# Three gated group-norm layers, then a two-way column convolution scan

A Trainium2 kernel in raw Bass, and a series of changes to it. Each change is traced through the code, then its result is given.

The kernel first takes the mean, variance and maximum of every image and channel plane, with VectorE and ScalarE dividing the images of each channel tile between them for the mean and variance, and VectorE taking every maximum. Three layers then normalise these statistics by group, find a median by a threshold search over transposed copies in PSUM, and fold a sigmoid gate into one scale and one shift per plane. After that a scan runs forward and back over 32 columns: TensorE multiplies the column state by split weights, ScalarE adds the bias, and VectorE adds the activated result to the next column. GpSimd builds masks and the low weight halves, and the sync queue moves columns in and out. Scratch tiles share bytes with the scan's state tiles, and semaphores, including `dve_link` between VectorE's own instructions, order the accesses to them.

## The inputs

The reference program's inputs, by name, type and shape:

~~~text
x: float32 [4, 1024, 32, 32]
L0_conv_cfc_w: float32 [1024, 3]
L0_conv_bn_w: float32 [1024]
L0_conv_bn_b: float32 [1024]
L1_conv_cfc_w: float32 [1024, 3]
L1_conv_bn_w: float32 [1024]
L1_conv_bn_b: float32 [1024]
L2_conv_cfc_w: float32 [1024, 3]
L2_conv_bn_w: float32 [1024]
L2_conv_bn_b: float32 [1024]
L3_conv_conv_w: float32 [1024, 1024, 1, 9]
L3_conv_conv_b: float32 [1024]
L3_conv_prelu_a: float32 []
~~~

## The kernel

This version passes the check below.

~~~python
import concourse.bass as bass
from concourse import mybir
from contextlib import ExitStack
import itertools
def gated_norm_and_column_scan_kernel(nc, x_cols, w_t, gate_params, conv_bias, prelu_slope, out_cols):
    fp32 = mybir.dt.float32
    fp32r = mybir.dt.float32r
    bf16 = mybir.dt.bfloat16
    i32 = mybir.dt.int32
    ALU = mybir.AluOpType
    ACT = mybir.ActivationFunctionType
    AX = mybir.AxisListType
    P, CT, COLS, NH = x_cols.shape
    N = 4
    H = NH // N
    C = CT * P
    PIX = H * COLS
    LAYERS = gate_params.shape[1]
    GROUP = C // 32
    NSTAT = 3
    MEDIAN_RANK = C * NSTAT // 2 - 1
    GN_EPS = 1e-5
    BN_DIV = 1.0 / (1.0 + 1e-5) ** 0.5
    HALF = C // 2
    STEPS = 2 * (COLS - 1)
    SEARCH_LO, SEARCH_WIDTH = -149 / 256, 2.0
    MARKS = P // N
    CELLS = [32, 32, 32, 32, 16]
    ROUNDS = len(CELLS)
    STEP = [SEARCH_WIDTH / 32 ** (k + 1) for k in range(ROUNDS - 1)]
    STEP.append(STEP[-1] / CELLS[-1])
    VALUES = NSTAT * CT
    SPREAD = VALUES * P
    ACT_SHARE = SPREAD // 2
    BIG = 1e30
    COPY_COL = COLS - 4
    WARM_UPS = 11
    ctx = ExitStack()
    with ctx:
        def sb(name, shape, dt=fp32):
            return ctx.enter_context(nc.sbuf_tensor(name, shape, dt))
        def pb(name, shape, dt=fp32):
            return ctx.enter_context(nc.psum_tensor(name, shape, dt))
        def sem(name):
            return ctx.enter_context(nc.semaphore(name))
        x_sb = sb("x_sb", [P, CT, COLS, NH])
        w_hi = sb("w_hi", [P, CT, C], fp32r)
        landing = ExitStack()
        w_raw = landing.enter_context(nc.sbuf_tensor("w_raw", [P, CT, C], fp32))
        landing.close()
        w_lo = sb("w_lo", [P, CT, C], fp32r)
        stage = sb("stage", [P, CT * NH])
        ident = sb("ident", [P, P])
        a_scale = sb("a_scale", [P, N, CT])
        a_shift = sb("a_shift", [P, N, CT])
        g_scale = sb("g_scale", [P, N, CT])
        g_shift = sb("g_shift", [P, N, CT])
        bias = sb("bias", [P, CT])
        neg_bias = sb("neg_bias", [P, CT])
        slope = sb("slope", [P, 1])
        neg_slope = sb("neg_slope", [P, 1])
        scratch = ExitStack()
        def tmp(name, shape, dt=fp32):
            return scratch.enter_context(nc.sbuf_tensor(name, shape, dt))
        bn_parts = tmp("bn_parts", [P, CT, N, 2, 6])
        mean_div = tmp("mean_div", [P, N, CT])
        mean_var = tmp("mean_var", [P, N, CT, 2])
        stat = tmp("stat", [P, N, NSTAT, CT])
        unit = tmp("unit", [P, N, NSTAT, CT])
        tall = tmp("tall", [P, N, NSTAT, CT])
        cube = tmp("cube", [P, N, NSTAT + 1, CT])
        below_flags = tmp("below_flags", [P, SPREAD - ACT_SHARE], mybir.dt.uint8)
        params = tmp("params", [P, LAYERS, NSTAT + 2, CT])
        group_ones = tmp("group_ones", [P, P])
        ones_bf = tmp("ones_bf", [P, P], bf16)
        ones = tmp("ones", [P, P])
        blocks_bf = tmp("blocks_bf", [P, P], bf16)
        places = tmp("places", [P, N])
        tick = tmp("tick", [P, 1])
        thr = tmp("thr", [P, ROUNDS])
        advance = tmp("advance", [P, ROUNDS])
        base = tmp("base", [P, ROUNDS + 1])
        last_step = tmp("last_step", [P, N])
        lo_by_image = tmp("lo_by_image", [P, N])
        below = tmp("below", [P, ROUNDS])
        balance = tmp("balance", [P, ROUNDS])
        excess = tmp("excess", [P, 1])
        under = tmp("under", [P, 1], bf16)
        under_steps = tmp("under_steps", [P, 2, N], bf16)
        spread = tmp("spread", [P, 2, N, VALUES])
        tops = tmp("tops", [P, 2 * N])
        middle = tmp("middle", [2 * N, 1])
        fold = tmp("fold", [2 * N, N])
        halves = tmp("halves", [2 * N, N])
        rstd = tmp("rstd", [P, 2, N, CT])
        var = tmp("var", [P, 2, N, CT])
        t1 = tmp("t1", [P, 2, N, CT])
        t2 = tmp("t2", [P, 2, N, CT])
        gate = tmp("gate", [P, N, CT])
        grow = tmp("grow", [P, N, CT])
        pull = tmp("pull", [P, N, CT])
        scaled = tmp("scaled", [P, N, CT])
        scratch.close()
        s_hi = sb("s_hi", [P, CT, NH], fp32r)
        s_lo = sb("s_lo", [P, CT, NH], fp32r)
        act_buf = sb("act_buf", [P, HALF])
        spreading = ExitStack()
        ps_values = spreading.enter_context(nc.psum_tensor("ps_values", [P, SPREAD], fp32))
        spreading.close()
        ps_prods = pb("ps_prods", [P, 2 * HALF])
        ps_prod = [ps_prods[:, c * HALF:(c + 1) * HALF] for c in range(2)]
        ps_turns = pb("ps_turns", [P, 2 * 512])
        ps_turn = [ps_turns[:, r * 512:(r + 1) * 512] for r in range(2)]
        ps_below = pb("ps_below", [P, 2 * 512])
        ps_group = pb("ps_group", [P, 512])
        ps_means = ps_group[:, 0:N * CT]
        ps_cell = ps_group[:, 64:65]
        ps_floors = ps_group[:, 128:128 + 2 * N]
        ps_second = pb("ps_second", [P, 512])
        ps_var = ps_second[:, 0:N * CT]
        ps_mid = ps_second[:, 64:64 + P]
        ps_med = ps_second[:, 256:256 + N]
        ps_warm = ps_below[:, 0:512]
        x_loaded = [[sem(f"x_loaded{ct}_{b}") for b in range(2)] for ct in range(CT)]
        act_summed = sem("act_summed")
        act_shift_done = sem("act_shift_done")
        params_loaded = sem("params_loaded")
        folded = sem("folded")
        masks_started = sem("masks_started")
        masks_ready = sem("masks_ready")
        w_loaded = [sem(f"w_loaded{ct}") for ct in range(CT)]
        w_hi_done = sem("w_hi_done")
        w_lo_done = sem("w_lo_done")
        dve_link = sem("dve_link")
        max_taken = sem("max_taken")
        halves_taken = sem("halves_taken")
        means_asked = sem("means_asked")
        means_given = sem("means_given")
        vars_asked = sem("vars_asked")
        vars_given = sem("vars_given")
        consts_ready = sem("consts_ready")
        unit_ready = sem("unit_ready")
        dve_copied = sem("dve_copied")
        act_copied = sem("act_copied")
        pool_copied = sem("pool_copied")
        x_back = sem("x_back")
        spread_low = sem("spread_low")
        spread_high = sem("spread_high")
        thr_ready = sem("thr_ready")
        base_ready = sem("base_ready")
        lo_ready = sem("lo_ready")
        act_counted = sem("act_counted")
        below_ready = sem("below_ready")
        under_ready = sem("under_ready")
        cells_counted = sem("cells_counted")
        floors_ready = sem("floors_ready")
        tops_ready = sem("tops_ready")
        tops_turned = sem("tops_turned")
        median_ready = sem("median_ready")
        median_spread = sem("median_spread")
        logits_ready = sem("logits_ready")
        gates_ready = sem("gates_ready")
        product_done = sem("product_done")
        raw_copied = sem("raw_copied")
        transposed = sem("transposed")
        biased = sem("biased")
        negated = sem("negated")
        above_added = sem("above_added")
        column_added = sem("column_added")
        hi_written = sem("hi_written")
        state_ready = sem("state_ready")
        a_state_read = sem("a_state_read")
        norm_scaled = sem("norm_scaled")
        norm_ready = sem("norm_ready")
        x_again = sem("x_again")
        gates_folded = sem("gates_folded")
        spare_scaled = sem("spare_scaled")
        spare_ready = sem("spare_ready")
        out_scaled = sem("out_scaled")
        out_shifted = sem("out_shifted")
        out_ready = sem("out_ready")
        out_stored = sem("out_stored")
        block = ctx.enter_context(nc.Block())
        W_LOADS = 2 * CT
        MASKS = 4
        CONSTS = 4 + ROUNDS - 1
        def w_half(tile, h):
            return tile[:, h // 2, (h % 2) * HALF:(h % 2 + 1) * HALF]
        def over_rows(v, cts=CT):
            return v[:, :, :].rearrange("p n c -> p c n").unsqueeze(3).broadcast_to([P, cts, N, H])
        def column(w, ct0=0, cts=CT):
            return x_sb[:, ct0:ct0 + cts, bass.ds(w, 1), :].rearrange("p c w m -> p c (w m)")
        def by_image(col):
            return col.rearrange("p c (n h) -> p c n h", n=N)
        waste = [t[:, :].rearrange("p (w h) -> p w h", w=COLS) for t in (ps_prods, ps_turns)]
        def vector_images(ct):
            return 1 if ct % 4 == 1 else 2
        act_passes = 1 + sum(2 * (N - vector_images(ct)) for ct in range(CT))
        def copies(k, c0):
            col = x_sb[:, c0:c0 + 4, COPY_COL + k, :].rearrange("p c (n j) -> p c n j", n=N)
            each = unit[:, :, k, c0:c0 + 4].rearrange("p n c -> p c n").unsqueeze(3).broadcast_to([P, 4, N, MARKS])
            return col, each
        discard = [stage[:, b * 512:(b + 1) * 512].bitcast(bf16).rearrange("p (w h) -> p w h", w=COLS) for b in range(2)]
        act_signs = stage[:, 0:ACT_SHARE // 2].bitcast(bf16)
        stage_col = stage[:, :].rearrange("p (c m) -> p c m", c=CT)
        spare_col = column(COLS - 1)
        @block.sync
        def _(sp):
            for ct in range(CT):
                for b in range(2):
                    cols = slice(b * COLS // 2, (b + 1) * COLS // 2)
                    sp.dma_start(x_sb[:, ct, cols, :], x_cols[:, ct, cols, :]).then_inc(x_loaded[ct][b], 16)
            for ct in range(CT):
                sp.dma_start(w_raw[:, ct, :], w_t[:, ct, :]).then_inc(w_loaded[ct], 16)
            sp.wait_ge(spread_high, LAYERS)
            sp.dma_start(x_sb[:, :, COPY_COL:COLS, :], x_cols[:, :, COPY_COL:COLS, :]).then_inc(x_back, 16)
            sp.wait_ge(median_spread, LAYERS)
            sp.dma_start(stage_col, x_cols[:, :, COLS - 1, :]).then_inc(x_again, 16)
            with sp.Fori(0, COLS - 2) as b:
                w = COLS - 1 - b
                sp.compute_val(w)
                sp.wait_ge(out_ready, b + 1)
                sp.dma_start(stage_col, x_cols[:, :, bass.ds(w - 1, 1), :].rearrange("p c w m -> p c (w m)"))\
                    .then_inc(x_again, 16)
                sp.dma_start(out_cols[bass.ds(w, 1)].rearrange("w p (c m) -> p c (w m)", c=CT), column(w))\
                    .then_inc(out_stored, 16)
            sp.wait_ge(out_stored, (COLS - 2) * 16)
            sp.dma_start(spare_col, x_cols[:, :, 0, :]).then_inc(x_again, 16)
            sp.wait_ge(out_ready, COLS - 1)
            sp.dma_start(out_cols[1].rearrange("p (c m) -> p c m", c=CT), column(1)).then_inc(out_stored, 16)
            for c in range(2):
                half = slice(4 * c, 4 * c + 4)
                sp.wait_ge(out_ready, COLS + c)
                sp.dma_start(out_cols[0].rearrange("p (c m) -> p c m", c=CT)[:, half, :], column(0, 4 * c, 4))\
                    .then_inc(out_stored, 16)
            sp.wait_ge(out_stored, (COLS + 1) * 16)
        @block.gpsimd
        def _(pool):
            pool.memset(ident[:, :], 0.0).then_inc(masks_started, 1)
            pool.memset(group_ones[:, :], 1.0 / GROUP).then_inc(masks_started, 1)
            pool.memset(ones_bf[:, :], 1.0).then_inc(masks_ready, 1)
            pool.memset(ones[:, :], 1.0).then_inc(masks_ready, 1)
            pool.wait_ge(masks_started, 2)
            pool.affine_select(out=ident[:, :], in_=ident[:, :], compare_op=ALU.not_equal, fill=1.0,
                               base=0, pattern=[[-1, P]], channel_multiplier=1).then_inc(masks_ready, 1)
            quads = P // GROUP
            by_group = group_ones[:, :].rearrange("p (q c) -> p q c", q=quads)
            pool.affine_select(out=by_group, in_=by_group, compare_op=ALU.is_ge, fill=0.0,
                               base=0, pattern=[[-GROUP, quads], [0, GROUP]], channel_multiplier=1)\
                .then_inc(masks_started, 1)
            pool.wait_ge(masks_started, 3)
            pool.affine_select(out=by_group, in_=by_group, compare_op=ALU.is_ge, fill=0.0,
                               base=GROUP - 1, pattern=[[GROUP, quads], [0, GROUP]], channel_multiplier=-1)\
                .then_inc(masks_ready, 1)
            pool.wait_ge(masks_ready, MASKS)
            pool.tensor_scalar(blocks_bf[:, :], group_ones[:, :], float(GROUP), 0.0, ALU.mult, ALU.add)\
                .then_inc(consts_ready, 1)
            image_of = group_ones[:, :].rearrange("p (n j) -> p n j", n=N)[:, :, 0]
            pool.tensor_scalar(last_step[:, :], image_of, GROUP * STEP[-1], 0.0, ALU.mult, ALU.add)\
                .then_inc(consts_ready, 1)
            pool.iota(places[:, :], [[-MARKS, N]], base=1, channel_multiplier=1,
                      allow_small_or_imprecise_dtypes=True).then_inc(masks_started, 1)
            pool.wait_ge(masks_started, 4)
            pool.tensor_tensor(places[:, :], places[:, :], image_of, ALU.mult).then_inc(masks_started, 1)
            pool.wait_ge(masks_started, 5)
            pool.tensor_tensor(places[:, 0:2], places[:, 0:2], places[:, 2:4], ALU.add).then_inc(masks_started, 1)
            pool.wait_ge(masks_started, 6)
            pool.tensor_tensor(places[:, 0:1], places[:, 0:1], places[:, 1:2], ALU.add).then_inc(masks_started, 1)
            pool.wait_ge(masks_started, 7)
            pool.tensor_scalar(tick[:, :], places[:, 0:1], float(GROUP), 0.0, ALU.mult, ALU.add).then_inc(masks_started, 1)
            pool.wait_ge(masks_started, 8)
            pool.tensor_scalar(thr[:, 0:1], tick[:, :], STEP[0], SEARCH_LO, ALU.mult, ALU.add)\
                .then_inc(consts_ready, 1)
            pool.tensor_scalar(base[:, 1:2], tick[:, :], STEP[1], SEARCH_LO, ALU.mult, ALU.add)\
                .then_inc(consts_ready, 1)
            for k in range(1, ROUNDS):
                step_on = STEP[k + 1] - STEP[k] if k < ROUNDS - 1 else -STEP[k]
                pool.tensor_scalar(advance[:, k:k + 1], tick[:, :], step_on, 0.0, ALU.mult, ALU.add)\
                    .then_inc(consts_ready, 1)
            pool.wait_ge(params_loaded, 48)
            pool.tensor_scalar(neg_bias[:, :], bias[:, :], -1.0, 0.0, ALU.mult, ALU.add).then_inc(folded, 1)
            pool.tensor_scalar(neg_slope[:, :], slope[:, :], -1.0, 0.0, ALU.mult, ALU.add).then_inc(folded, 1)
            for layer in range(LAYERS):
                pool.tensor_scalar(params[:, layer, NSTAT, :], params[:, layer, NSTAT, :], BN_DIV, 0.0,
                                   ALU.mult, ALU.add).then_inc(folded, 1)
                pool.wait_ge(folded, 2 * layer + 3)
                pool.tensor_tensor(params[:, layer, 0:NSTAT, :], params[:, layer, 0:NSTAT, :],
                                   params[:, layer, NSTAT, :].unsqueeze(1).broadcast_to([P, NSTAT, CT]),
                                   ALU.mult).then_inc(folded, 1)
            pool.wait_ge(consts_ready, CONSTS)
            w_halves = iter(range(W_LOADS))
            def split_low():
                for h in itertools.islice(w_halves, 1):
                    pool.wait_ge(w_hi_done, h // 2 + 1)
                    pool.tensor_tensor(w_half(w_lo, h), w_half(w_raw, h), w_half(w_hi, h).bitcast(fp32), ALU.subtract)\
                        .then_inc(w_lo_done, 1)
            for layer in range(LAYERS):
                pool.wait_ge(unit_ready, 2 * layer + 2)
                pool.tensor_copy(*copies(2, 4)).then_inc(pool_copied, 1)
                pool.wait_ge(spread_high, layer + 1)
                if layer > 0:
                    split_low()
                split_low()
                for k in range(1, ROUNDS):
                    pool.wait_ge(thr_ready, layer * (ROUNDS - 1) + k)
                    pool.tensor_tensor(base[:, k + 1:k + 2], thr[:, k:k + 1], advance[:, k:k + 1], ALU.add)\
                        .then_inc(base_ready, 1)
                    if k == ROUNDS - 1:
                        pool.wait_ge(base_ready, (layer + 1) * (ROUNDS - 1))
                        firsts = ident[:, :].rearrange("p (n j) -> p n j", n=N)[:, :, 0]
                        pool.tensor_scalar(lo_by_image[:, :], firsts, base[:, ROUNDS:ROUNDS + 1], 0.0, ALU.mult, ALU.add)\
                            .then_inc(lo_ready, 1)
                    split_low()
            pool.wait_ge(gates_folded, 1)
            pool.wait_ge(x_again, COLS * 16)
            pool.tensor_tensor(by_image(spare_col), by_image(spare_col), over_rows(a_scale), ALU.mult)\
                .then_inc(spare_scaled, 1)
            pool.wait_ge(spare_scaled, 1)
            pool.tensor_tensor(by_image(spare_col), by_image(spare_col), over_rows(a_shift), ALU.add)\
                .then_inc(spare_ready, 1)
        @block.scalar
        def _(act):
            act.dma_start(params[:, :, :, :], gate_params).then_inc(params_loaded, 16)
            act.dma_start(bias[:, :], conv_bias).then_inc(params_loaded, 16)
            act.dma_start(slope[:, :], prelu_slope.partition_broadcast(P)).then_inc(params_loaded, 16)
            act.wait_ge(masks_ready, 2)
            act.activation(ps_prods[0:2 * N, 0:1], ones[0:2 * N, 0:1], ACT.Sigmoid).then_inc(act_summed, 1)
            passes = 1
            def plane_sum(n, ct, func, out, **affine):
                nonlocal passes
                if passes >= 2:
                    act.wait_ge(act_summed, passes - 1)
                act.activation(waste[passes % 2], x_sb[:, ct, :, n * H:(n + 1) * H], func,
                               accum_out=out, **affine).then_inc(act_summed, 1)
                passes += 1
            for ct in range(CT):
                for b in range(2):
                    act.wait_ge(x_loaded[ct][b], 16)
                mine = range(vector_images(ct), N)
                for n in mine:
                    plane_sum(n, ct, ACT.Copy, mean_var[:, n, ct, 0:1], scale=1.0 / PIX)
                act.wait_ge(act_summed, passes)
                act.activation(mean_div[:, mine[0]:N, ct], mean_var[:, mine[0]:N, ct, 0], ACT.Copy,
                               scale=-PIX ** -0.5).then_inc(act_shift_done, 1)
                act.wait_ge(act_shift_done, ct + 1)
                for n in mine:
                    plane_sum(n, ct, ACT.Square, mean_var[:, n, ct, 1:2], scale=PIX ** -0.5,
                              bias=mean_div[:, n, ct:ct + 1])
            w_tiles = iter(range(CT))
            def split_high(count):
                for ct in itertools.islice(w_tiles, count):
                    act.wait_ge(w_loaded[ct], 16)
                    act.activation(w_hi[:, ct, :], w_raw[:, ct, :], ACT.Copy).then_inc(w_hi_done, 1)
            def count_signs(layer, k):
                act.activation(act_signs, ps_values[:, 0:ACT_SHARE], ACT.Sign, bias=thr[:, k:k + 1], scale=-1.0,
                               accum_out=balance[:, k:k + 1]).then_inc(act_counted, 1)
            split_high(3)
            act.wait_ge(consts_ready, CONSTS)
            for layer in range(LAYERS):
                act.wait_ge(unit_ready, 2 * layer + 1)
                for c0 in (0, 4):
                    act.activation(*copies(0, c0), ACT.Copy).then_inc(act_copied, 1)
                act.wait_ge(unit_ready, 2 * layer + 2)
                act.activation(*copies(2, 0), ACT.Copy).then_inc(act_copied, 1)
                act.wait_ge(spread_low, layer + 1)
                if layer > 0:
                    act.wait_ge(act_counted, layer * ROUNDS)
                count_signs(layer, 0)
                for k in range(1, ROUNDS):
                    act.wait_ge(thr_ready, layer * (ROUNDS - 1) + k)
                    act.wait_ge(act_counted, layer * ROUNDS + k)
                    count_signs(layer, k)
                act.wait_ge(logits_ready, layer + 1)
                act.activation(gate[:, :, :], gate[:, :, :], ACT.Sigmoid).then_inc(gates_ready, 1)
                split_high(3)
            act.wait_ge(params_loaded, 48)
            act.wait_ge(folded, 2)
            with act.Fori(0, STEPS) as i:
                for c in range(2):
                    act.wait_ge(product_done, i * 2 + (c + 1))
                    for r in range(2):
                        half = slice(r * 256, r * 256 + 256)
                        act.wait_ge(column_added, i * 4 + (2 * c + r + 3))
                        act.activation(act_buf[:, half], ps_prod[c][:, half], ACT.Copy).then_inc(raw_copied, 1)
                    for r in range(2):
                        act.wait_ge(transposed, i * 4 + (2 * c + r + 1))
                        for j in range(2):
                            ct = 4 * c + 2 * r + j
                            last = act.activation(act_buf[:, (2 * r + j) * P:(2 * r + j + 1) * P],
                                                  ps_turn[r][:, j * P:(j + 1) * P], ACT.Identity,
                                                  bias=bias[:, ct:ct + 1])
                        last.then_inc(biased, 1)
                        for j in range(2):
                            ct = 4 * c + 2 * r + j
                            last = act.activation(ps_below[:, r * 512 + j * P:r * 512 + (j + 1) * P],
                                                  ps_turn[r][:, j * P:(j + 1) * P], ACT.Relu,
                                                  bias=neg_bias[:, ct:ct + 1], scale=-1.0)
                        last.then_inc(negated, 1)
        @block.tensor
        def _(pe):
            pe.wait_ge(masks_ready, MASKS)
            pe.wait_ge(consts_ready, CONSTS)
            def keep_warm(count, bank):
                for _ in range(count):
                    pe.matmul(bank[:, :], ones_bf[:, :], ones_bf[:, :].unsqueeze(1).broadcast_to([P, 4, P]), start=True, stop=True)
            pe.wait_ge(act_summed, act_passes - 4)
            keep_warm(10, ps_warm)
            for layer in range(LAYERS + 1):
                pe.wait_ge(means_asked, layer + 1)
                pe.matmul(ps_means, group_ones[:, :], stat[:, :, 0, :], start=True, stop=True)\
                    .then_inc(means_given, 1)
                keep_warm(1, ps_warm)
                pe.wait_ge(vars_asked, layer + 1)
                pe.matmul(ps_var, group_ones[:, :], t1[:, 0, :, :].rearrange("p n c -> p (n c)"),
                          start=True, stop=True).then_inc(vars_given, 1)
                if layer == LAYERS:
                    break
                keep_warm(8, ps_warm)
                for s in range(VALUES):
                    k, c = divmod(s, CT)
                    if s == 0:
                        pe.wait_ge(act_copied, 3 * layer + 1)
                    if s == 4:
                        pe.wait_ge(act_copied, 3 * layer + 2)
                    if s == 8:
                        pe.wait_ge(dve_copied, 2 * layer + 1)
                    if s == 12:
                        pe.wait_ge(dve_copied, 2 * layer + 2)
                    if s == 16:
                        pe.wait_ge(act_copied, 3 * layer + 3)
                    if s == 20:
                        pe.wait_ge(pool_copied, layer + 1)
                    last = pe.transpose(ps_values[:, s * P:(s + 1) * P], x_sb[:, c, COPY_COL + k, :], ident[:, :])
                    if s == ACT_SHARE // P - 1:
                        last.then_inc(spread_low, 1)
                last.then_inc(spread_high, 1)
                keep_warm(3, ps_second)
                for k in range(ROUNDS - 1):
                    pe.wait_ge(under_ready, layer * (ROUNDS - 1) + k + 1)
                    pe.matmul(ps_cell, blocks_bf[:, :], under[:, :], start=True, stop=True).then_inc(cells_counted, 1)
                    if k < ROUNDS - 2:
                        keep_warm(4, ps_second)
                pe.wait_ge(lo_ready, layer + 1)
                pe.matmul(ps_floors, ones[:, :], lo_by_image[:, :].unsqueeze(1).broadcast_to([P, 2, N]),
                          start=True, stop=False)
                pe.wait_ge(below_ready, layer + 1)
                pe.matmul(ps_floors, ones_bf[:, :], under_steps[:, :, :].rearrange("p u n -> p (u n)"),
                          start=False, stop=True).then_inc(floors_ready, 1)
                pe.wait_ge(tops_ready, layer + 1)
                pe.matmul(ps_mid[0:2 * N, 0:P], tops[:, :], ident[:, :], start=True, stop=True)\
                    .then_inc(tops_turned, 1)
                pe.wait_ge(median_ready, layer + 1)
                pe.matmul(ps_med, ones[0:2 * N, :], halves[:, :], start=True, stop=True)\
                    .then_inc(median_spread, 1)
                keep_warm(4, ps_warm)
            pe.wait_ge(w_lo_done, W_LOADS)
            for _ in range(WARM_UPS - 3):
                pe.matmul(ps_warm, w_hi[:, 0, 0:P], w_hi[:, 0, 0:HALF], start=True, stop=True)
            pe.matmul(ps_warm, w_hi[:, 0, 0:P], w_hi[:, 0:4, 0:P], start=True, stop=True)
            pe.matmul(ps_warm, w_hi[:, 0, 0:P], w_hi[:, 0, 0:P].unsqueeze(1).broadcast_to([P, 4, P]), start=True, stop=True)
            pe.matmul(ps_warm, w_hi[:, 0, 0:P], w_hi[:, 0, 0:8].unsqueeze(1).broadcast_to([P, 64, 8]), start=True, stop=True)
            pe.matmul(ps_warm, w_hi[:, 0, 0:P], w_hi[:, 0, 1:HALF + 1], start=True, stop=True)
            def unit_products(c, k, between=None):
                w_cols = slice(c * HALF, (c + 1) * HALF)
                pe.matmul(ps_prod[c], s_hi[:, k, :], w_hi[:, k, w_cols], start=(k == 0), stop=False)
                if between:
                    between()
                pe.matmul(ps_prod[c], s_hi[:, k, :], w_lo[:, k, w_cols], start=False, stop=False)
                return pe.matmul(ps_prod[c], s_lo[:, k, :], w_hi[:, k, w_cols],
                                 start=False, stop=(k == CT - 1))
            def turn(r, copies):
                pe.wait_ge(raw_copied, copies)
                for j in range(2):
                    q = 2 * r + j
                    last = pe.transpose(ps_turn[r][:, j * P:(j + 1) * P], act_buf[:, q * P:(q + 1) * P], ident[:, :])
                last.then_inc(transposed, 1)
            def scan_step(i, first):
                for k in range(4):
                    if k % 2 == 0:
                        pe.wait_ge(state_ready, i * 4 + (k // 2 + 1))
                    if k == 1 and not first:
                        unit_products(0, k, lambda: turn(0, i * 4 - 1))
                        turn(1, i * 4)
                    else:
                        unit_products(0, k)
                for k in range(2):
                    unit_products(1, k)
                for k in range(4, CT):
                    if k % 2 == 0:
                        pe.wait_ge(state_ready, i * 4 + (k // 2 + 1))
                    last = unit_products(0, k)
                last.then_inc(product_done, 1)
                unit_products(1, 2)
                unit_products(1, 3, lambda: turn(0, i * 4 + 1)).then_inc(a_state_read, 1)
                turn(1, i * 4 + 2)
                for k in range(4, CT):
                    last = unit_products(1, k)
                last.then_inc(product_done, 1)
            scan_step(0, True)
            scan_step(1, False)
            with pe.Fori(2, STEPS, 2) as i:
                scan_step(i, False)
                scan_step(i + 1, False)
            for r in range(2):
                turn(r, 4 * STEPS - 1 + r)
        @block.vector
        def _(dve):
            links = [0]
            def link(ins):
                links[0] += 1
                ins.then_inc(dve_link, 1)
                dve.wait_ge(dve_link, links[0])
            def rsqrt(out, a, u, v):
                link(dve.tensor_scalar(out.bitcast(i32), a.bitcast(i32), -0.5, float(0x5F3759DF), ALU.mult, ALU.add))
                for _ in range(3):
                    link(dve.tensor_tensor(u, out, out, ALU.mult))
                    link(dve.scalar_tensor_tensor(v, u, -0.5, a, ALU.mult, ALU.mult))
                    link(dve.scalar_tensor_tensor(out, v, 1.5, out, ALU.add, ALU.mult))
            group_var, plane_var = var[:, 0, :, :], var[:, 1, :, :]
            group_rstd, plane_rstd = rstd[:, 0, :, :], rstd[:, 1, :, :]
            bn_halves = 0
            for ct in range(CT):
                for b in range(2):
                    dve.wait_ge(x_loaded[ct][b], 16)
                    cols = slice(b * COLS // 2, (b + 1) * COLS // 2)
                    for n in range(vector_images(ct)):
                        dve.bn_stats(bn_parts[:, ct, n, b, :], x_sb[:, ct, cols, n * H:(n + 1) * H])\
                            .then_inc(halves_taken, 1)
                        bn_halves += 1
                    if b == 1:
                        dve.wait_ge(halves_taken, bn_halves)
                        for n in range(vector_images(ct)):
                            dve.bn_aggr(mean_var[:, n, ct, :], bn_parts[:, ct, n, :, :].rearrange("p b s -> p (b s)"))
                        for n in range(N):
                            taken = N * ct + n
                            if taken >= 2:
                                dve.wait_ge(max_taken, taken - 1)
                            dve.tensor_scalar(discard[n % 2], x_sb[:, ct, :, n * H:(n + 1) * H], 1.0, -3e38,
                                              ALU.mult, ALU.max, accum_out=stat[:, n, 1, ct:ct + 1])\
                                .then_inc(max_taken, 1)
            dve.wait_ge(max_taken, N * CT)
            dve.wait_ge(act_summed, act_passes)
            dve.tensor_copy(stat[:, :, 0, :], mean_var[:, :, :, 0]).then_inc(means_asked, 1)
            dve.tensor_scalar(plane_var, mean_var[:, :, :, 1], PIX / (PIX - 1.0), 1e-30, ALU.mult, ALU.max)
            dve.memset(a_scale[:, :, :], 1.0)
            link(dve.memset(a_shift[:, :, :], 0.0))
            dve.wait_ge(masks_ready, MASKS)
            dve.wait_ge(consts_ready, CONSTS)
            dve.wait_ge(params_loaded, 48)
            dve.wait_ge(folded, 2 * LAYERS + 2)
            dve.tensor_tensor(fold[:, :], ident[0:2 * N, 0:N], ident[0:2 * N, N:2 * N], ALU.add)
            def group_norm(layer):
                if layer > 0:
                    dve.tensor_tensor(plane_var, stat[:, :, 2, :], stat[:, :, 2, :], ALU.mult)
                dve.wait_ge(means_given, layer + 1)
                means = ps_means.rearrange("p (n c) -> p n c", n=N)
                link(dve.tensor_tensor(unit[:, :, 0:2, :], stat[:, :, 0:2, :],
                                       means.unsqueeze(2).broadcast_to([P, N, 2, CT]), ALU.subtract))
                link(dve.tensor_tensor(t2[:, 0, :, :], unit[:, :, 0, :], unit[:, :, 0, :], ALU.mult))
                dve.scalar_tensor_tensor(t1[:, 0, :, :], plane_var, (PIX - 1.0) / PIX, t2[:, 0, :, :],
                                         ALU.mult, ALU.add).then_inc(vars_asked, 1)
                if layer > 0:
                    link(dve.tensor_tensor(pull[:, :, :], pull[:, :, :], grow[:, :, :], ALU.mult))
                    dve.tensor_tensor(a_scale[:, :, :], a_scale[:, :, :], scaled[:, :, :], ALU.add)
                    link(dve.tensor_tensor(a_shift[:, :, :], a_shift[:, :, :], pull[:, :, :], ALU.add))
                link(dve.tensor_tensor(pull[:, :, :], a_shift[:, :, :], means, ALU.subtract))
                dve.wait_ge(vars_given, layer + 1)
                link(dve.tensor_scalar(group_var.rearrange("p n c -> p (n c)"), ps_var,
                                       GN_EPS, None, ALU.add))
                if layer > 0:
                    rsqrt(group_rstd, group_var, t1[:, 0, :, :], t2[:, 0, :, :])
                else:
                    both = "p a n c -> p (a n c)"
                    rsqrt(*(t[:, :, :, :].rearrange(both) for t in (rstd, var, t1, t2)))
                    link(dve.tensor_tensor(stat[:, :, 2, :], plane_var, plane_rstd, ALU.mult))
            def median(layer):
                values = unit[:, :, :, :].rearrange("p n k c -> p n (k c)")
                dve.wait_ge(spread_high, layer + 1)
                for k in range(ROUNDS):
                    if k > 0:
                        dve.wait_ge(thr_ready, layer * (ROUNDS - 1) + k)
                    link(dve.tensor_scalar(below_flags[:, :], ps_values[:, ACT_SHARE:SPREAD], thr[:, k:k + 1],
                                           ACT_SHARE / 2 - MEDIAN_RANK - 0.25, ALU.is_lt, ALU.add,
                                           accum_out=below[:, k:k + 1]))
                    dve.wait_ge(act_counted, layer * ROUNDS + k + 1)
                    if k < ROUNDS - 1:
                        dve.scalar_tensor_tensor(under[:, :], below[:, k:k + 1], -2.0, balance[:, k:k + 1],
                                                 ALU.mult, ALU.is_ge).then_inc(under_ready, 1)
                        if k > 0:
                            dve.wait_ge(base_ready, layer * (ROUNDS - 1) + k)
                        dve.wait_ge(cells_counted, layer * (ROUNDS - 1) + k + 1)
                        dve.scalar_tensor_tensor(thr[:, k + 1:k + 2], ps_cell, STEP[k], base[:, k + 1:k + 2],
                                                 ALU.mult, ALU.add).then_inc(thr_ready, 1)
                last = ROUNDS - 1
                link(dve.scalar_tensor_tensor(excess[:, :], balance[:, last:last + 1], 0.5, below[:, last:last + 1],
                                              ALU.mult, ALU.add))
                for upper in range(2):
                    ins = dve.scalar_tensor_tensor(under_steps[:, upper, :], excess[:, :].broadcast_to([P, N]),
                                                   float(upper), last_step[:, :], ALU.is_le, ALU.mult)
                ins.then_inc(below_ready, 1)
                dve.wait_ge(floors_ready, layer + 1)
                floors = ps_floors.rearrange("p (u n) -> p u n", u=2)
                each = values.unsqueeze(1).broadcast_to([P, 2, N, VALUES])
                link(dve.tensor_tensor(spread[:, :, :, :], each,
                                       floors.unsqueeze(3).broadcast_to([P, 2, N, VALUES]), ALU.is_lt))
                link(dve.scalar_tensor_tensor(spread[:, :, :, :], spread[:, :, :, :], -BIG, each,
                                              ALU.mult, ALU.subtract))
                dve.tensor_reduce(tops[:, :].rearrange("p (u n) -> p u n", u=2), spread[:, :, :, :], AX.X, ALU.max)\
                    .then_inc(tops_ready, 1)
                dve.wait_ge(tops_turned, layer + 1)
                link(dve.tensor_reduce(middle[:, :], ps_mid[0:2 * N, 0:P], AX.X, ALU.max))
                dve.tensor_scalar(halves[:, :], fold[:, :], middle[:, 0:1], -0.5, ALU.mult, ALU.mult)\
                    .then_inc(median_ready, 1)
                dve.wait_ge(median_spread, layer + 1)
            for layer in range(LAYERS):
                dve.tensor_copy(cube[:, :, NSTAT, :],
                                params[:, layer, NSTAT + 1, :].unsqueeze(1).broadcast_to([P, N, CT]))
                group_norm(layer)
                dve.tensor_tensor(unit[:, :, 0:2, :], unit[:, :, 0:2, :],
                                  group_rstd.unsqueeze(2).broadcast_to([P, N, 2, CT]), ALU.mult).then_inc(unit_ready, 1)
                dve.tensor_tensor(unit[:, :, 2, :], stat[:, :, 2, :], group_rstd, ALU.mult).then_inc(unit_ready, 1)
                dve.wait_ge(unit_ready, 2 * layer + 1)
                for c0 in (0, 4):
                    dve.tensor_copy(*copies(1, c0)).then_inc(dve_copied, 1)
                median(layer)
                link(dve.tensor_tensor(tall[:, :, :, :].rearrange("p n k c -> p n (k c)"),
                                       unit[:, :, :, :].rearrange("p n k c -> p n (k c)"),
                                       ps_med.unsqueeze(2).broadcast_to([P, N, VALUES]), ALU.subtract))
                dve.tensor_tensor(cube[:, :, 0:NSTAT, :], tall[:, :, :, :], tall[:, :, :, :], ALU.mult)
                weights = params[:, layer, 0:NSTAT, :].unsqueeze(1).broadcast_to([P, N, NSTAT, CT])
                link(dve.tensor_tensor(tall[:, :, :, :], tall[:, :, :, :], weights, ALU.mult))
                link(dve.tensor_tensor(cube[:, :, 0:NSTAT, :], cube[:, :, 0:NSTAT, :], tall[:, :, :, :], ALU.mult))
                dve.tensor_reduce(gate[:, :, :], cube[:, :, :, :].rearrange("p n k c -> p n c k"), AX.X, ALU.add)\
                    .then_inc(logits_ready, 1)
                dve.wait_ge(gates_ready, layer + 1)
                link(dve.tensor_tensor(tall[:, :, :, :], unit[:, :, :, :],
                                       gate[:, :, :].unsqueeze(2).broadcast_to([P, N, NSTAT, CT]), ALU.mult))
                dve.tensor_tensor(stat[:, :, :, :], stat[:, :, :, :], tall[:, :, :, :], ALU.add)\
                    .then_inc(means_asked, 1)
                link(dve.tensor_tensor(grow[:, :, :], gate[:, :, :], group_rstd, ALU.mult))
                dve.tensor_tensor(scaled[:, :, :], a_scale[:, :, :], grow[:, :, :], ALU.mult)
            group_norm(LAYERS)
            dve.tensor_tensor(g_scale[:, :, :], a_scale[:, :, :], group_rstd, ALU.mult).then_inc(gates_folded, 1)
            link(dve.tensor_tensor(g_shift[:, :, :], pull[:, :, :], group_rstd, ALU.mult))
            def norm_column(w, count):
                dve.tensor_tensor(by_image(column(w)), by_image(column(w)), over_rows(g_scale), ALU.mult)\
                    .then_inc(norm_scaled, 1)
                dve.wait_ge(norm_scaled, count + 1)
                dve.tensor_tensor(by_image(column(w)), by_image(column(w)), over_rows(g_shift), ALU.add)\
                    .then_inc(norm_ready, 1)
            def state_high(w, ct0, nth):
                dve.wait_ge(column_added, nth)
                dve.tensor_scalar(s_hi[:, ct0:ct0 + 2, :], column(w, ct0, 2), 1.0, None, ALU.mult)\
                    .then_inc(hi_written, 1)
            def state_low(w, ct0, nth):
                dve.wait_ge(hi_written, nth)
                dve.tensor_tensor(s_lo[:, ct0:ct0 + 2, :], column(w, ct0, 2),
                                  s_hi[:, ct0:ct0 + 2, :].bitcast(fp32), ALU.subtract).then_inc(state_ready, 1)
            def scan_step(i, w, last=False):
                for c in range(2):
                    def add_above(r):
                        y = act_buf[:, r * 256:(r + 1) * 256].rearrange("p (c m) -> p c m", c=2)
                        col = column(w, 4 * c + 2 * r, 2)
                        dve.wait_ge(biased, i * 4 + (2 * c + r + 1))
                        dve.scalar_tensor_tensor(col, y, 0.0, col, ALU.max, ALU.add).then_inc(above_added, 1)
                    def add_below(r):
                        below = ps_below[:, r * 512:r * 512 + 256].rearrange("p (c m) -> p c m", c=2)
                        col = column(w, 4 * c + 2 * r, 2)
                        dve.wait_ge(above_added, i * 4 + (2 * c + r + 1))
                        dve.wait_ge(negated, i * 4 + (2 * c + r + 1))
                        dve.scalar_tensor_tensor(col, below, neg_slope[:, 0:1], col, ALU.mult, ALU.add)\
                            .then_inc(column_added, 1)
                    nth = i * 4 + (2 * c + 5)
                    add_above(0)
                    add_below(0)
                    add_above(1)
                    if not last:
                        if c == 0:
                            dve.wait_ge(a_state_read, i + 1)
                        state_high(w, 4 * c, nth)
                        state_low(w, 4 * c, nth)
                    add_below(1)
                    if not last:
                        state_high(w, 4 * c + 2, nth + 1)
                        state_low(w, 4 * c + 2, nth + 1)
                    else:
                        half = slice(4 * c, 4 * c + 4)
                        col = column(w, 4 * c, 4)
                        dve.wait_ge(column_added, nth + 1)
                        dve.wait_ge(spare_ready, 1)
                        dve.tensor_tensor(col, col, spare_col[:, half, :], ALU.add).then_inc(out_ready, 1)
            def gated_column(nth):
                dve.wait_ge(x_again, nth * 16)
                dve.tensor_tensor(by_image(stage_col), by_image(stage_col), over_rows(a_scale), ALU.mult)\
                    .then_inc(out_scaled, 1)
                dve.wait_ge(out_scaled, nth)
                dve.tensor_tensor(by_image(stage_col), by_image(stage_col), over_rows(a_shift), ALU.add)\
                    .then_inc(out_shifted, 1)
            def output_column(w, nth, pairs):
                dve.wait_ge(state_ready, pairs)
                dve.wait_ge(out_shifted, nth)
                dve.tensor_tensor(column(w), column(w), stage_col, ALU.add).then_inc(out_ready, 1)
            for q in range(4):
                pair = by_image(column(0, 2 * q, 2))
                scale, shift = (v[:, :, 2 * q:2 * q + 2].rearrange("p n c -> p c n").unsqueeze(3)
                                .broadcast_to([P, 2, N, H]) for v in (g_scale, g_shift))
                link(dve.tensor_tensor(pair, pair, scale, ALU.mult))
                dve.tensor_tensor(pair, pair, shift, ALU.add).then_inc(column_added, 1)
                state_high(0, 2 * q, q + 1)
                state_low(0, 2 * q, q + 1)
            dve.wait_ge(x_back, 16)
            norm_column(1, 0)
            with dve.Fori(0, COLS - 2) as i:
                dve.wait_ge(norm_ready, i + 1)
                scan_step(i, i + 1)
                norm_column(i + 2, i + 1)
            dve.wait_ge(norm_ready, COLS - 1)
            scan_step(COLS - 2, COLS - 1)
            gated_column(1)
            output_column(COLS - 1, 1, 4 * COLS)
            with dve.Fori(0, COLS - 2) as b:
                w = COLS - 2 - b
                dve.compute_val(w)
                scan_step(b + (COLS - 1), w)
                gated_column(b + 2)
                output_column(w, b + 2, (b + COLS) * 4 + 4)
            scan_step(STEPS - 1, 0, last=True)
def kernel(x, L0_conv_cfc_w, L0_conv_bn_w, L0_conv_bn_b, L1_conv_cfc_w, L1_conv_bn_w, L1_conv_bn_b,
           L2_conv_cfc_w, L2_conv_bn_w, L2_conv_bn_b, L3_conv_conv_w, L3_conv_conv_b, L3_conv_prelu_a):
    import numpy as np
    import concourse.bacc as bacc
    from concourse.bass_utils import run_bass_kernel_spmd
    x = np.asarray(x)
    n, c, h, w = x.shape
    p, ct = 128, c // 128
    x_cols = np.ascontiguousarray(x.reshape(n, ct, p, h, w).transpose(2, 1, 4, 0, 3)).reshape(p, ct, w, n * h)
    w_t = np.ascontiguousarray(np.asarray(L3_conv_conv_w)[:, :, 0, 4].T.reshape(ct, p, c).transpose(1, 0, 2))
    by_tile = lambda v: np.asarray(v).reshape(ct, p, -1).transpose(1, 2, 0)
    gates = np.ascontiguousarray(np.stack([
        np.concatenate([by_tile(a), by_tile(b), by_tile(d)], axis=1)
        for a, b, d in ((L0_conv_cfc_w, L0_conv_bn_w, L0_conv_bn_b),
                        (L1_conv_cfc_w, L1_conv_bn_w, L1_conv_bn_b),
                        (L2_conv_cfc_w, L2_conv_bn_w, L2_conv_bn_b))], axis=1))
    bias = np.ascontiguousarray(by_tile(L3_conv_conv_b)[:, 0, :])
    slope = np.asarray(L3_conv_prelu_a).reshape(1)
    nc = bacc.Bacc("TRN2", target_bir_lowering=False, num_devices=1)
    arrays = {"x_cols": x_cols, "w_t": w_t, "gates": gates, "conv_bias": bias, "prelu_slope": slope}
    args = [nc.dram_tensor(name, a.shape, mybir.dt.from_np(a.dtype), kind="ExternalInput").ap()
            for name, a in arrays.items()]
    out = nc.dram_tensor("out_cols", (w, p, ct * n * h), mybir.dt.float32, kind="ExternalOutput").ap()
    gated_norm_and_column_scan_kernel(nc, *args, out)
    got = run_bass_kernel_spmd(nc, [arrays], core_ids=[0]).results[0]["out_cols"]
    return np.ascontiguousarray(got.reshape(w, p, ct, n, h).transpose(3, 2, 1, 4, 0)).reshape(n, c, h, w)
~~~

## The check

Each version is built for the chip and then run in the instruction-level simulator with its race detector on. The run must end, and the outputs must be finite and agree with the reference within bounds. A version can fail by a data race (a PSUM bank conflict among them), a semaphore race, a deadlock, NaN or inf, wrong values, a read of memory that it has not written, or a refusal by the build. The simulator fills memory that was never written with NaN and refuses most reads of bytes that still belong to an earlier tile.

## Change 1, to the kernel above

~~~diff
--- before.py
+++ after.py
@@ -194,7 +194,7 @@
             return col.rearrange("p c (n h) -> p c n h", n=N)
         waste = [t[:, :].rearrange("p (w h) -> p w h", w=COLS) for t in (ps_prods, ps_turns)]
         def vector_images(ct):
-            return 1 if ct % 4 == 1 else 2
+            return 2 - ct % 2
         act_passes = 1 + sum(2 * (N - vector_images(ct)) for ct in range(CT))
         def copies(k, c0):
             col = x_sb[:, c0:c0 + 4, COPY_COL + k, :].rearrange("p c (n j) -> p c n j", n=N)
@@ -528,9 +528,6 @@
                             .then_inc(halves_taken, 1)
                         bn_halves += 1
                     if b == 1:
-                        dve.wait_ge(halves_taken, bn_halves)
-                        for n in range(vector_images(ct)):
-                            dve.bn_aggr(mean_var[:, n, ct, :], bn_parts[:, ct, n, :, :].rearrange("p b s -> p (b s)"))
                         for n in range(N):
                             taken = N * ct + n
                             if taken >= 2:
@@ -538,6 +535,9 @@
                             dve.tensor_scalar(discard[n % 2], x_sb[:, ct, :, n * H:(n + 1) * H], 1.0, -3e38,
                                               ALU.mult, ALU.max, accum_out=stat[:, n, 1, ct:ct + 1])\
                                 .then_inc(max_taken, 1)
+                        dve.wait_ge(halves_taken, bn_halves)
+                        for n in range(vector_images(ct)):
+                            dve.bn_aggr(mean_var[:, n, ct, :], bn_parts[:, ct, n, :, :].rearrange("p b s -> p (b s)"))
             dve.wait_ge(max_taken, N * CT)
             dve.wait_ge(act_summed, act_passes)
             dve.tensor_copy(stat[:, :, 0, :], mean_var[:, :, :, 0]).then_inc(means_asked, 1)
~~~

The change sets the number of images per channel tile whose statistics VectorE takes to `2 - ct % 2` and moves each tile's `bn_aggr` calls behind its four maximum passes. Two things are to be checked: whether every `bn_aggr` write to `mean_var` has completed before the `tensor_copy` into `stat` reads it, and whether ScalarE's passes fill exactly the remaining images and agree with `act_passes`.

Twelve `bn_aggr` calls write `mean_var`: two for each even `ct`, one for each odd. Each tile now issues its four counted `tensor_scalar` passes, then `dve.wait_ge(halves_taken, bn_halves)`, then `bn_aggr`, which increments nothing. For `ct` 0 to 6 the next tile's counted passes stand behind the `bn_aggr` calls. For `ct` 7 the thirty-second increment of `max_taken` comes from the pass with `n` 3, and the `bn_aggr` into `mean_var[:, 0, 7, :]` is issued after it. `dve.wait_ge(max_taken, N * CT)` is therefore met without that write.

ScalarE's `mine = range(vector_images(ct), N)` takes two images of an even tile and three of an odd one, the complement of VectorE's. Two passes each make 16 + 24 = 40, and the first Sigmoid makes 41, equal to `act_passes`. That wait covers ScalarE's entries only.

So `dve.tensor_copy(stat[:, :, 0, :], mean_var[:, :, :, 0])` reads an entry whose write nothing orders. The Trainium skill's page "VectorE: DVE Perf Modes" says the pipeline drain does not make such a same-engine read safe. This is a data race on `mean_var`.

Verdict: it fails with a data race.

Result: the version failed with a data race.

~~~text
RaceCondition: Single-core race (core 0)
READ(mean_var) without proper synchronization with prior op WRITE(mean_var) which is DVE instruction #68, but this READ is only synchronized with DVE instructions through #67.
Prior Instruction I-1188 : DVE BNStatsAggregate wait:S[halves_taken]>=24 out=[dt.float32@mean_var_set+14:[[64, 128], [1, 2]]] in=[dt.float32@bn_parts_set+336:[[384, 128], [1, 12]]] 
Current Instruction I-1191 : DVE TensorCopy wait:S[act_summed]>=41 out=[dt.float32@stat_set:[[96, 128], [24, 4], [1, 8]]] in=[dt.float32@mean_var_set:[[64, 128], [2, 32]]]  update:S[means_asked]++1
Prior Instruction Traceback:
  File
~~~

## Change 2, to the kernel above

~~~diff
--- before.py
+++ after.py
@@ -63,6 +63,7 @@
         def tmp(name, shape, dt=fp32):
             return scratch.enter_context(nc.sbuf_tensor(name, shape, dt))
         bn_parts = tmp("bn_parts", [P, CT, N, 2, 6])
+        half_max = tmp("half_max", [P, 2, N, CT])
         mean_div = tmp("mean_div", [P, N, CT])
         mean_var = tmp("mean_var", [P, N, CT, 2])
         stat = tmp("stat", [P, N, NSTAT, CT])
@@ -132,8 +133,6 @@
         w_hi_done = sem("w_hi_done")
         w_lo_done = sem("w_lo_done")
         dve_link = sem("dve_link")
-        max_taken = sem("max_taken")
-        halves_taken = sem("halves_taken")
         means_asked = sem("means_asked")
         means_given = sem("means_given")
         vars_asked = sem("vars_asked")
@@ -194,13 +193,12 @@
             return col.rearrange("p c (n h) -> p c n h", n=N)
         waste = [t[:, :].rearrange("p (w h) -> p w h", w=COLS) for t in (ps_prods, ps_turns)]
         def vector_images(ct):
-            return 1 if ct % 4 == 1 else 2
+            return 2 - ct % 2
         act_passes = 1 + sum(2 * (N - vector_images(ct)) for ct in range(CT))
         def copies(k, c0):
             col = x_sb[:, c0:c0 + 4, COPY_COL + k, :].rearrange("p c (n j) -> p c n j", n=N)
             each = unit[:, :, k, c0:c0 + 4].rearrange("p n c -> p c n").unsqueeze(3).broadcast_to([P, 4, N, MARKS])
             return col, each
-        discard = [stage[:, b * 512:(b + 1) * 512].bitcast(bf16).rearrange("p (w h) -> p w h", w=COLS) for b in range(2)]
         act_signs = stage[:, 0:ACT_SHARE // 2].bitcast(bf16)
         stage_col = stage[:, :].rearrange("p (c m) -> p c m", c=CT)
         spare_col = column(COLS - 1)
@@ -518,27 +516,21 @@
                     link(dve.scalar_tensor_tensor(out, v, 1.5, out, ALU.add, ALU.mult))
             group_var, plane_var = var[:, 0, :, :], var[:, 1, :, :]
             group_rstd, plane_rstd = rstd[:, 0, :, :], rstd[:, 1, :, :]
-            bn_halves = 0
             for ct in range(CT):
                 for b in range(2):
                     dve.wait_ge(x_loaded[ct][b], 16)
                     cols = slice(b * COLS // 2, (b + 1) * COLS // 2)
                     for n in range(vector_images(ct)):
-                        dve.bn_stats(bn_parts[:, ct, n, b, :], x_sb[:, ct, cols, n * H:(n + 1) * H])\
-                            .then_inc(halves_taken, 1)
-                        bn_halves += 1
+                        last = dve.bn_stats(bn_parts[:, ct, n, b, :], x_sb[:, ct, cols, n * H:(n + 1) * H])
                     if b == 1:
-                        dve.wait_ge(halves_taken, bn_halves)
+                        link(last)
                         for n in range(vector_images(ct)):
                             dve.bn_aggr(mean_var[:, n, ct, :], bn_parts[:, ct, n, :, :].rearrange("p b s -> p (b s)"))
-                        for n in range(N):
-                            taken = N * ct + n
-                            if taken >= 2:
-                                dve.wait_ge(max_taken, taken - 1)
-                            dve.tensor_scalar(discard[n % 2], x_sb[:, ct, :, n * H:(n + 1) * H], 1.0, -3e38,
-                                              ALU.mult, ALU.max, accum_out=stat[:, n, 1, ct:ct + 1])\
-                                .then_inc(max_taken, 1)
-            dve.wait_ge(max_taken, N * CT)
+                    last = dve.tensor_reduce(half_max[:, b, :, ct],
+                                             x_sb[:, ct, cols, :].rearrange("p w (n h) -> p n w h", n=N),
+                                             AX.XY, ALU.max)
+            link(last)
+            dve.tensor_tensor(stat[:, :, 1, :], half_max[:, 0, :, :], half_max[:, 1, :, :], ALU.max)
             dve.wait_ge(act_summed, act_passes)
             dve.tensor_copy(stat[:, :, 0, :], mean_var[:, :, :, 0]).then_inc(means_asked, 1)
             dve.tensor_scalar(plane_var, mean_var[:, :, :, 1], PIX / (PIX - 1.0), 1e-30, ALU.mult, ALU.max)
~~~

The change takes plane maxima with a `tensor_reduce` per half into a new `half_max`, drops `max_taken`, `halves_taken` and `discard`, and sets `vector_images` to `2 - ct % 2`. Two things are to be checked: whether the remaining `link` calls order every read of `bn_parts`, `half_max` and `mean_var` after its writes, and whether the scratch tiles, shifted by `half_max`, are dead before `s_hi`, `s_lo` and `act_buf` are written.

At `b == 1`, `link(last)` waits for the tile's newest `bn_stats`. VectorE's queue is strict FIFO, as the Trainium skill's page "PSUM — Partial Sum Buffer" states, so all of that tile's `bn_parts` writes precede `bn_aggr`. Sixteen `tensor_reduce` calls fill the 2 × 8 slices of `half_max`, each behind its `x_loaded[ct][b]` wait. The last is issued after the final `bn_aggr`, and the closing `link(last)` waits for it, so `half_max` and VectorE's part of `mean_var` are complete before they are read. ScalarE's part is covered by `act_passes`, 41. The new `stat[:, :, 1, :]` is read in `group_norm`, behind `link(dve.memset(a_shift[:, :, :], 0.0))`.

`half_max` shifts later scratch tiles by 256 bytes. Before `s_hi` is written, VectorE has waited for `vars_given` 4, TensorE's last scratch read; `gates_ready` 3, ScalarE's last use; and `floors_ready` 3, which needs GpSimd's final `lo_ready`. Its own uses end at the `link` on `g_shift`. `s_lo` follows `hi_written`, and `act_buf` follows `product_done`. Every scratch tile is dead, whatever its offset.

Verdict: it passes the check.

Result: the version passed the check.

## Change 3, on top of change 2

This one passes the check and is taken as given; later changes start from it.

~~~diff
--- before.py
+++ after.py
@@ -199,6 +199,7 @@
             col = x_sb[:, c0:c0 + 4, COPY_COL + k, :].rearrange("p c (n j) -> p c n j", n=N)
             each = unit[:, :, k, c0:c0 + 4].rearrange("p n c -> p c n").unsqueeze(3).broadcast_to([P, 4, N, MARKS])
             return col, each
+        junk = stage[:, :].rearrange("p (w h) -> p w h", w=COLS)
         act_signs = stage[:, 0:ACT_SHARE // 2].bitcast(bf16)
         stage_col = stage[:, :].rearrange("p (c m) -> p c m", c=CT)
         spare_col = column(COLS - 1)
@@ -452,12 +453,8 @@
                     .then_inc(median_spread, 1)
                 keep_warm(4, ps_warm)
             pe.wait_ge(w_lo_done, W_LOADS)
-            for _ in range(WARM_UPS - 3):
+            for _ in range(WARM_UPS):
                 pe.matmul(ps_warm, w_hi[:, 0, 0:P], w_hi[:, 0, 0:HALF], start=True, stop=True)
-            pe.matmul(ps_warm, w_hi[:, 0, 0:P], w_hi[:, 0:4, 0:P], start=True, stop=True)
-            pe.matmul(ps_warm, w_hi[:, 0, 0:P], w_hi[:, 0, 0:P].unsqueeze(1).broadcast_to([P, 4, P]), start=True, stop=True)
-            pe.matmul(ps_warm, w_hi[:, 0, 0:P], w_hi[:, 0, 0:8].unsqueeze(1).broadcast_to([P, 64, 8]), start=True, stop=True)
-            pe.matmul(ps_warm, w_hi[:, 0, 0:P], w_hi[:, 0, 1:HALF + 1], start=True, stop=True)
             def unit_products(c, k, between=None):
                 w_cols = slice(c * HALF, (c + 1) * HALF)
                 pe.matmul(ps_prod[c], s_hi[:, k, :], w_hi[:, k, w_cols], start=(k == 0), stop=False)
~~~

## Change 4, on top of change 3

~~~diff
--- before.py
+++ after.py
@@ -523,11 +523,11 @@
                         link(last)
                         for n in range(vector_images(ct)):
                             dve.bn_aggr(mean_var[:, n, ct, :], bn_parts[:, ct, n, :, :].rearrange("p b s -> p (b s)"))
-                    last = dve.tensor_reduce(half_max[:, b, :, ct],
-                                             x_sb[:, ct, cols, :].rearrange("p w (n h) -> p n w h", n=N),
-                                             AX.XY, ALU.max)
+                    if b == 1:
+                        for n in range(N):
+                            last = dve.tensor_scalar(junk, x_sb[:, ct, :, n * H:(n + 1) * H], 1.0, -3e38,
+                                                     ALU.mult, ALU.max, accum_out=stat[:, n, 1, ct:ct + 1])
             link(last)
-            dve.tensor_tensor(stat[:, :, 1, :], half_max[:, 0, :, :], half_max[:, 1, :, :], ALU.max)
             dve.wait_ge(act_summed, act_passes)
             dve.tensor_copy(stat[:, :, 0, :], mean_var[:, :, :, 0]).then_inc(means_asked, 1)
             dve.tensor_scalar(plane_var, mean_var[:, :, :, 1], PIX / (PIX - 1.0), 1e-30, ALU.mult, ALU.max)
~~~

The change takes each plane's maximum with a `tensor_scalar` that accumulates into `stat` and writes its elementwise output to `junk`, in place of the reductions through `half_max`. Two things are to be checked: whether successive writes to `junk` are ordered as the race detector requires, and whether the closing `link(last)` orders all accumulated maxima in `stat` and all `bn_aggr` results in `mean_var` before their readers.

`junk` is the whole of `stage`, and all four `tensor_scalar` passes of a tile write all 1024 columns of it. For `ct` 0, VectorE issues two `bn_stats` per half, then `link(last)`, which waits for the fourth of them. Two `bn_aggr` and the passes for `n` 0 and `n` 1 follow. Neither pass carries a `then_inc`, and no wait stands between them. When the pass for `n` 1 writes `stage`, the newest VectorE instruction known to be complete is that fourth `bn_stats`, which precedes the pass for `n` 0. The two writes to the same bytes are unordered, and the detector reports a data race on `stage`.

The closing `link(last)` sits on the pass for `n` 3 of `ct` 7. VectorE's queue is strict FIFO, so that wait covers all 32 maxima in `stat` and every `bn_aggr` before it; this place holds.

The maxima go to separate columns of `stat`, and no instruction reads `junk`. The order of these dead writes would change no output on a chip: only the detector's rule is broken.

Verdict: it fails with a data race.

Result: the version failed with a data race.

~~~text
RaceCondition: Single-core race (core 0)
WRITE(stage) without proper synchronization with prior op WRITE(stage) which is DVE instruction #7, but this WRITE is only synchronized with DVE instructions through #4.
Prior Instruction I-1075 : DVE TensorScalarPtr out=[dt.float32@stage_set:[[1024, 128], [1, 1024]], dt.float32@stat_set+8:[[96, 128], [1, 1]]] in=[dt.float32@x_sb_set:[[32768, 128], [128, 32], [1, 32]], 1, -300000000000000000000000000000000000000] op0=AluOpType.mult reverse0=False op1=AluOpType.max reverse1=False apply_transpose=False is_tensor_scalar_addr=False is_scalar_tensor_tensor=False is_tensor_tensor_scan=False negate_second_output=False 
[cut]
~~~
